# A change to a kernel

A Trainium2 kernel in Tile for eight cores. Each change is traced through the code before it is run; then its result is given, and at the end why.

## The inputs

From the reference program:

~~~python
kernel_name = 'mk_prb_d1_jaxref_r4_27c7b6'
~~~

The reference program's inputs, by name, type and shape, before any split over the cores:

~~~text
L0_attn_x: bfloat16 [4, 1024, 256]
L0_attn_W: bfloat16 [512, 256]
L0_ffn_Wq: bfloat16 [256, 256]
L0_ffn_Wk_c: bfloat16 [256, 64]
L0_ffn_Wv_c: bfloat16 [256, 64]
L0_ffn_Wk: bfloat16 [64, 256]
L0_ffn_Wv: bfloat16 [64, 256]
L0_ffn_Wo: bfloat16 [256, 256]
L0_ffn_W_shared_in: bfloat16 [256, 1024]
L0_ffn_W_shared_out: bfloat16 [512, 256]
L0_ffn_W1_shared: bfloat16 [256, 1024]
L0_ffn_W2_experts: bfloat16 [8, 512, 256]
L0_ffn_Wg_gate: bfloat16 [256, 2]
L0_ffn_We_gate: bfloat16 [256, 8]
L0_ffn_group_bias: bfloat16 [2]
L0_ffn_expert_bias: bfloat16 [8]
L0_ffn_norm1_w: bfloat16 [256]
L0_ffn_norm2_w: bfloat16 [256]
~~~

## The kernel

This version passes the check below. Lines that stand in the diff are not repeated here, as marked.

~~~python
import numpy as np
import concourse.bass as bass
import concourse.tile as tile
from concourse import mybir
BF = mybir.dt.bfloat16
HF = mybir.dt.float16
F32 = mybir.dt.float32
ALU = mybir.AluOpType
ACTF = mybir.ActivationFunctionType
AX = mybir.AxisListType
SHIFT2 = 30.0
def input_shard_spec():
    return {"L0_attn_x": (("core_a", "core_b"), None, None)}
def _tables():
    inv = 1.0 / 10000.0 ** (np.arange(0, 16, 2, dtype=np.float64) / 16)
    pos = np.arange(1024, dtype=np.float64)
    ang = pos[:, None] * inv[None, :]
    sin, cos = np.sin(ang), np.cos(ang)
    c16 = np.repeat(cos, 2, axis=1).T
    sgn = np.where(np.arange(16) % 2 == 0, -1.0, 1.0)[:, None]
    s16 = np.repeat(sin, 2, axis=1).T * sgn
    tk, tq = [], []
    for h in range(2):
        own = np.concatenate([np.arange(128) + 128 * (2 * i + h) for i in range(4)])
        oth = np.concatenate([np.arange(128) + 128 * (2 * i + 1 - h) for i in range(4)])
        order = np.concatenate([own, oth])
        t = np.concatenate([c16[:, order], s16[:, order]], 0)
        tk.append(np.tile(t, (4, 1)))
        cq = np.tile(c16[:, own], (8, 1)) * 0.25
        sq = np.tile(s16[:, own], (8, 1)) * 0.25
        tq.append(np.stack([cq, sq], 1))
    tk = np.stack(tk).astype(np.float16)
    tq = np.stack(tq).astype(np.float16)
    k = np.arange(128)
    tri = (k[:, None] <= k[None, :]).astype(np.float16)
    msk = np.stack([np.stack([tri, np.full((128, 128), float(h))], 1) for h in range(2)]).astype(np.float16)
    return tk, tq, msk
def kernel(tc, ins, outs):
    nc = tc.nc
    out = outs[0]
    I = {k.replace("L0_", ""): v for k, v in ins.items()}
    tk_np, tq_np, msk_np = _tables()
    d_tk = nc.inline_tensor(tk_np, name="tabk")
    d_tq = nc.inline_tensor(tq_np, name="tabq")
    d_msk = nc.inline_tensor(msk_np, name="maskd")
# ... lines 46 to 62 stand in the diff
        x = I["attn_x"][0].rearrange("(i t p) d -> t p i d", t=2, p=128)
# ... lines 64 to 115 stand in the diff
        kd = wkab[0:64, :, 1, :].rearrange("p h (e t) -> p h e t", t=2)
        nc.vector.tensor_copy(kd[:, :, :, 0], wk_s[:, :, :, 1])
        nc.vector.tensor_copy(kd[:, :, :, 1], wk_s[:, :, :, 0])
        wqa = cst.tile([128, 32, 2, 16], BF, name="wqa")
        wqb = cst.tile([128, 32, 2, 16], BF, name="wqb")
        wq_v = wq_n[:].rearrange("p k (h e) -> p (k h) e", e=16)
        wq_s = wq_n[:].rearrange("p k (h e t) -> p (k h) e t", e=8, t=2)
        for dup in range(2):
            nc.gpsimd.tensor_copy(wqa[:, :, dup, :], wq_v)
            qd = wqb[:, :, dup, :].rearrange("p h (e t) -> p h e t", t=2)
            nc.gpsimd.tensor_copy(qd[:, :, :, 0], wq_s[:, :, :, 1])
            nc.gpsimd.tensor_copy(qd[:, :, :, 1], wq_s[:, :, :, 0])
# ... lines 128 to 139 stand in the diff
            nc.gpsimd.tensor_tensor(o, t[:], mh[:, 0:n], op=ALU.pow)
        xn = cst.tile([128, 8, 256], HF, name="xn")
# ... lines 142 to 406 stand in the diff
~~~

## The check

Each version is built for the chip and then run in the instruction-level simulator with its race detector on. The run must end, and the outputs must be finite and agree with the reference within bounds. A version can fail by a data race, a semaphore race, a deadlock, NaN or inf, wrong values, a read of memory that it has not written, or a refusal by the build. The simulator fills memory that was never written with NaN and refuses most reads of bytes that still belong to an earlier tile. Tile gives a tile its slot at its first write; tiles of one tag take their slots in the order in which the code first writes them, while other ready work may be reordered; a deadlock over slots is found when the kernel is built.

## Change 1, to the kernel above

~~~diff
--- before.py
+++ after.py
@@ -46,17 +46,28 @@
     d_idh = nc.inline_tensor(np.eye(128, dtype=np.float16), name="ident16")
     d_idf = nc.inline_tensor(np.eye(128, dtype=np.float32), name="ident32")
     tl = (np.arange(4)[None, :] < np.arange(4)[:, None]).astype(np.float32)
-    d_tl = nc.inline_tensor(np.broadcast_to(tl.reshape(1, 16), (128, 16)).copy(), name="trilow")
+    d_tl = nc.inline_tensor(np.broadcast_to(tl.reshape(1, 1, 16), (128, 2, 16)).copy(), name="trilow")
     from contextlib import ExitStack
     with ExitStack() as es:
         cst = es.enter_context(tc.sbuf_pool(name="cst", bufs=1))
         work = es.enter_context(tc.sbuf_pool(name="work", bufs=2))
-        pp = es.enter_context(tc.sbuf_pool(name="pp", bufs=4))
-        ps_sc = es.enter_context(tc.psum_pool(name="ps_sc", bufs=2))
-        ps_pv = es.enter_context(tc.psum_pool(name="ps_pv", bufs=1))
-        ps_mm = es.enter_context(tc.psum_pool(name="ps_mm", bufs=3))
+        pp = es.enter_context(tc.sbuf_pool(name="pp", bufs=7))
+        ps = es.enter_context(tc.psum_pool(name="ps", bufs=1))
+        uid = [0]
+        def bank(b, shape, dt, nm, nb=1):
+            uid[0] += 1
+            return ps.tile(shape, dt, offset=2048 * b, name=f"{nm}_{uid[0]}")
+        free_banks = [7, 6, 5, 4, 3, 2, 1, 0]
+        rot = [0]
         def mm_tile(shape, dt=F32, nm="mm"):
-            return ps_mm.tile(shape, dt, tag="mm", name=nm)
+            b = free_banks[rot[0] % len(free_banks)]
+            rot[0] += 1
+            return bank(b, shape, dt, nm)
+        sc_rot = [0]
+        def sc_tile():
+            b = 2 * (sc_rot[0] % 3)
+            sc_rot[0] += 1
+            return bank(b, [128, 2, 512], F32, "sc")
         pid = nc.sync.partition_id()
         h = nc.sync.snap(pid % 2, min_val=0, max_val=1)
         ho = nc.sync.snap(1 - h, min_val=0, max_val=1)
@@ -64,52 +75,63 @@
         x_all = cst.tile([128, 8, 256], BF, name="x_all")
         nc.sync.dma_start(out=x_all[:, 0:4, :], in_=x[bass.ds(h, 1)].squeeze(0))
         nc.sync.dma_start(out=x_all[:, 4:8, :], in_=x[bass.ds(ho, 1)].squeeze(0))
+        kp = lambda a: a.rearrange("(k p) c -> p k c", p=128)
         idh = cst.tile([128, 128], HF, name="idh")
         nc.scalar.dma_start(out=idh[:], in_=d_idh[:, :])
         wkvc = cst.tile([128, 2, 128], BF, name="wkvc")
-        nc.scalar.dma_start(out=wkvc[:, :, 0:64], in_=I["ffn_Wk_c"][:, :].rearrange("(k p) c -> p k c", p=128))
-        nc.scalar.dma_start(out=wkvc[:, :, 64:128], in_=I["ffn_Wv_c"][:, :].rearrange("(k p) c -> p k c", p=128))
+        nc.scalar.dma_start(out=wkvc[:, :, 0:64], in_=kp(I["ffn_Wk_c"][:, :]))
+        nc.scalar.dma_start(out=wkvc[:, :, 64:128], in_=kp(I["ffn_Wv_c"][:, :]))
         wk_n = cst.tile([64, 256], BF, name="wk_n")
         nc.scalar.dma_start(out=wk_n[:], in_=I["ffn_Wk"][:, :])
         wq_n = cst.tile([128, 2, 256], BF, name="wq_n")
-        nc.scalar.dma_start(out=wq_n[:], in_=I["ffn_Wq"][:, :].rearrange("(k p) c -> p k c", p=128))
-        wv = cst.tile([128, 256], BF, name="wv")
-        nc.gpsimd.memset(wv[0:64, :], 0.0)
-        nc.gpsimd.dma_start(out=wv[64:128, :], in_=I["ffn_Wv"][:, :])
+        nc.scalar.dma_start(out=wq_n[:], in_=kp(I["ffn_Wq"][:, :]))
         tk = cst.tile([128, 1024], HF, name="tk")
         nc.sync.dma_start(out=tk[:], in_=d_tk[bass.ds(h, 1), :, :].squeeze(0))
         tq = cst.tile([128, 2, 512], HF, name="tq")
         nc.sync.dma_start(out=tq[:], in_=d_tq[bass.ds(h, 1), :, :, :].squeeze(0))
+        wv = cst.tile([128, 256], BF, name="wv")
+        nc.vector.memset(wv[0:64, :], 0.0)
+        nc.scalar.dma_start(out=wv[64:128, :], in_=I["ffn_Wv"][:, :])
         msk = cst.tile([128, 2, 128], HF, name="msk")
         nc.sync.dma_start(out=msk[:], in_=d_msk[bass.ds(h, 1), :, :, :].squeeze(0))
         idf = cst.tile([128, 128], F32, name="idf")
-        nc.gpsimd.dma_start(out=idf[:], in_=d_idf[:, :])
+        nc.sync.dma_start(out=idf[:], in_=d_idf[:, :])
         w_at = cst.tile([128, 4, 256], BF, name="w_at")
-        nc.gpsimd.dma_start(out=w_at[:], in_=I["attn_W"][:, :].rearrange("(k p) c -> p k c", p=128))
+        nc.sync.dma_start(out=w_at[:], in_=kp(I["attn_W"][:, :]))
         wo = cst.tile([128, 2, 256], BF, name="wo")
-        nc.gpsimd.dma_start(out=wo[:], in_=I["ffn_Wo"][:, :].rearrange("(k p) c -> p k c", p=128))
+        nc.sync.dma_start(out=wo[:], in_=kp(I["ffn_Wo"][:, :]))
         n1 = cst.tile([128, 256], BF, name="n1")
-        nc.gpsimd.dma_start(out=n1[:], in_=I["ffn_norm1_w"][:].partition_broadcast(128))
+        nc.sync.dma_start(out=n1[:], in_=I["ffn_norm1_w"][:].partition_broadcast(128))
         n2 = cst.tile([128, 256], BF, name="n2")
-        nc.gpsimd.dma_start(out=n2[:], in_=I["ffn_norm2_w"][:].partition_broadcast(128))
+        nc.sync.dma_start(out=n2[:], in_=I["ffn_norm2_w"][:].partition_broadcast(128))
         gw = cst.tile([128, 2, 10], BF, name="gw")
-        nc.gpsimd.dma_start(out=gw[:, :, 0:2], in_=I["ffn_Wg_gate"][:, :].rearrange("(k p) c -> p k c", p=128))
-        nc.gpsimd.dma_start(out=gw[:, :, 2:10], in_=I["ffn_We_gate"][:, :].rearrange("(k p) c -> p k c", p=128))
+        nc.sync.dma_start(out=gw[:, :, 0:2], in_=kp(I["ffn_Wg_gate"][:, :]))
+        nc.sync.dma_start(out=gw[:, :, 2:10], in_=kp(I["ffn_We_gate"][:, :]))
         gb = cst.tile([128, 10], BF, name="gb")
-        nc.gpsimd.dma_start(out=gb[:, 0:2], in_=I["ffn_group_bias"][:].partition_broadcast(128))
-        nc.gpsimd.dma_start(out=gb[:, 2:10], in_=I["ffn_expert_bias"][:].partition_broadcast(128))
-        trl = cst.tile([128, 16], F32, name="trl")
-        nc.gpsimd.dma_start(out=trl[:], in_=d_tl[:, :])
+        nc.sync.dma_start(out=gb[:, 0:2], in_=I["ffn_group_bias"][:].partition_broadcast(128))
+        nc.sync.dma_start(out=gb[:, 2:10], in_=I["ffn_expert_bias"][:].partition_broadcast(128))
+        trl = cst.tile([128, 2, 16], F32, name="trl")
+        nc.sync.dma_start(out=trl[:], in_=d_tl[:, :, :])
         win = cst.tile([128, 2, 2, 1024], BF, name="win")
-        nc.sync.dma_start(out=win[:, :, 0, :], in_=I["ffn_W_shared_in"][:, :].rearrange("(k p) c -> p k c", p=128))
-        nc.sync.dma_start(out=win[:, :, 1, :], in_=I["ffn_W1_shared"][:, :].rearrange("(k p) c -> p k c", p=128))
+        nc.sync.dma_start(out=win[:, :, 0, :], in_=kp(I["ffn_W_shared_in"][:, :]))
+        nc.sync.dma_start(out=win[:, :, 1, :], in_=kp(I["ffn_W1_shared"][:, :]))
         wso = cst.tile([128, 4, 256], BF, name="wso")
-        nc.sync.dma_start(out=wso[:], in_=I["ffn_W_shared_out"][:, :].rearrange("(k p) c -> p k c", p=128))
+        nc.sync.dma_start(out=wso[:], in_=kp(I["ffn_W_shared_out"][:, :]))
         w2 = cst.tile([128, 4, 8, 256], BF, name="w2")
         for e in range(8):
-            nc.sync.dma_start(out=w2[:, :, e, :], in_=I["ffn_W2_experts"][e].rearrange("(k p) c -> p k c", p=128))
+            nc.sync.dma_start(out=w2[:, :, e, :], in_=kp(I["ffn_W2_experts"][e]))
+        V = cst.tile([128, 8, 16, 32], HF, name="V")
+        nc.gpsimd.memset(V[:, :, :, 16:32].rearrange("p s h e -> p (s h) e"), 1.0)
+        mh = cst.tile([128, 4], F32, name="mh")
+        nc.gpsimd.memset(mh[:], -0.5)
+        sh_neg = cst.tile([128, 1], F32, name="sh_neg")
+        nc.vector.memset(sh_neg[:], -SHIFT2)
+        onesb = cst.tile([128, 1], BF, name="onesb")
+        nc.vector.memset(onesb[:], 1.0)
+        idb = cst.tile([128, 128], BF, name="idb")
+        nc.vector.tensor_copy(idb[:], idh[:])
         wkab = cst.tile([128, 16, 2, 16], BF, name="wkab")
-        nc.gpsimd.memset(wkab[64:128], 0.0)
+        nc.vector.memset(wkab[64:128], 0.0)
         wk_v = wk_n[:].rearrange("p (h e) -> p h e", e=16)
         wk_s = wk_n[:].rearrange("p (h e t) -> p h e t", e=8, t=2)
         nc.vector.tensor_copy(wkab[0:64, :, 0, :], wk_v)
@@ -128,12 +150,6 @@
         wqa_f = wqa[:].rearrange("p (k h) t e -> p k (h t e)", k=2)
         wqb_f = wqb[:].rearrange("p (k h) t e -> p k (h t e)", k=2)
         wkab_f = wkab[:].rearrange("p h t e -> p (h t e)")
-        n1s = cst.tile([128, 256], F32, name="n1s")
-        nc.gpsimd.tensor_scalar(n1s[:], n1[:], 16.0, None, op0=ALU.mult)
-        n2s = cst.tile([128, 256], F32, name="n2s")
-        nc.gpsimd.tensor_scalar(n2s[:], n2[:], 16.0, None, op0=ALU.mult)
-        mh = cst.tile([128, 4], F32, name="mh")
-        nc.gpsimd.memset(mh[:], -0.5)
         def rsqrt(o, i, eps, n):
             t = work.tile([128, n], F32, name=f"rt{n}")
             nc.gpsimd.tensor_scalar(t[:], i, eps, None, op0=ALU.add)
@@ -142,265 +158,344 @@
         xnT = cst.tile([128, 2, 1024], HF, name="xnT")
         mv = cst.tile([128, 8, 2], F32, name="mv")
         rs = cst.tile([128, 8], F32, name="rs")
+        nb = cst.tile([128, 8], F32, name="nb")
         for g in range(2):
+            sl = slice(4 * g, 4 * g + 4)
             for s in range(4 * g, 4 * g + 4):
                 st = work.tile([128, 6], F32, name="st")
                 nc.vector.bn_stats(st[:], x_all[:, s, :])
                 nc.vector.bn_aggr(mv[:, s, :], st[:])
-            rsqrt(rs[:, 4 * g:4 * g + 4], mv[:, 4 * g:4 * g + 4, 1], 1e-5, 4)
+            rsqrt(rs[:, sl], mv[:, sl, 1], 1e-5, 4)
+        for g in range(2):
+            sl = slice(4 * g, 4 * g + 4)
+            nc.vector.scalar_tensor_tensor(nb[:, sl], mv[:, sl, 0], -1.0, rs[:, sl], op0=ALU.mult, op1=ALU.mult)
             for s in range(4 * g, 4 * g + 4):
-                nc.vector.tensor_scalar(xn[:, s, :], x_all[:, s, :], mv[:, s, 0:1], rs[:, s:s + 1], op0=ALU.subtract, op1=ALU.mult)
+                if s % 2 == 0:
+                    nc.vector.tensor_scalar(xn[:, s, :], x_all[:, s, :], mv[:, s, 0:1], rs[:, s:s + 1], op0=ALU.subtract, op1=ALU.mult)
+                else:
+                    nc.scalar.activation(xn[:, s, :], x_all[:, s, :], ACTF.Identity, bias=nb[:, s:s + 1], scale=rs[:, s:s + 1])
             for k in range(2):
                 tp = mm_tile([128, 4, 128], HF, "tp")
                 for j in range(4):
                     nc.tensor.transpose(tp[:, j, :], xn[:, 4 * g + j, k * 128:(k + 1) * 128], idh[:])
-                nc.vector.tensor_copy(xnT[:, k, 512 * g:512 * g + 512], tp[:].rearrange("p a b -> p (a b)"))
+                dst = xnT[:, k, 512 * g:512 * g + 512]
+                if k == 0:
+                    nc.vector.tensor_copy(dst, tp[:].rearrange("p a b -> p (a b)"))
+                else:
+                    nc.scalar.copy(dst, tp[:].rearrange("p a b -> p (a b)"))
         kvcT = cst.tile([128, 1024], HF, name="kvcT")
         for g in range(2):
             p = mm_tile([128, 512], F32, "kvp")
             for k in range(2):
                 nc.tensor.matmul(p[:], lhsT=wkvc[:, k, :], rhs=xnT[:, k, 512 * g:512 * g + 512], start=(k == 0), stop=(k == 1))
-            nc.vector.tensor_copy(kvcT[:, 512 * g:512 * g + 512], p[:])
+            if g == 0:
+                nc.vector.tensor_copy(kvcT[:, 512 * g:512 * g + 512], p[:])
+            else:
+                nc.scalar.copy(kvcT[:, 512 * g:512 * g + 512], p[:])
         kT = [cst.tile([128, 1024], HF, name=f"kT{c}") for c in range(4)]
         qT = [cst.tile([128, 512], HF, name=f"qT{c}") for c in range(4)]
-        V = cst.tile([128, 8, 16, 32], HF, name="V")
-        nc.gpsimd.memset(V[:], 1.0)
-        def kproj(c):
-            for g in range(2):
-                p = mm_tile([128, 512], F32, "kp")
-                nc.tensor.matmul(p[:], lhsT=wkab_f[:, c * 128:(c + 1) * 128], rhs=kvcT[:, 512 * g:512 * g + 512], start=True, stop=True)
-                nc.vector.tensor_mul(kT[c][:, 512 * g:512 * g + 512], p[:], tk[:, 512 * g:512 * g + 512])
-        def qproj(c):
-            u = []
-            for i, wf in enumerate((wqa_f, wqb_f)):
-                p = mm_tile([128, 512], F32, "qp")
-                for k in range(2):
-                    nc.tensor.matmul(p[:], lhsT=wf[:, k, c * 128:(c + 1) * 128], rhs=xnT[:, k, 0:512], start=(k == 0), stop=(k == 1))
-                t = work.tile([128, 512], F32, name=f"qr{i}")
-                nc.vector.tensor_mul(t[:], p[:], tq[:, i, :])
-                u.append(t)
-            nc.gpsimd.tensor_add(qT[c][:], u[0][:], u[1][:])
-        def vproj():
-            for s2 in range(4):
-                p = mm_tile([128, 2, 256], F32, "vp")
-                for j in range(2):
-                    s = 2 * s2 + j
-                    nc.tensor.matmul(p[:, j, :], lhsT=kvcT[:, s * 128:(s + 1) * 128], rhs=wv[:], start=True, stop=True)
-                nc.vector.tensor_copy(
-                    V[:, 2 * s2:2 * s2 + 2, :, 0:16].rearrange("p s h e -> p (s h) e"),
-                    p[:].rearrange("p s (h e) -> p (s h) e", e=16))
+        def kproj(c, g):
+            p = mm_tile([128, 512], F32, "kp")
+            nc.tensor.matmul(p[:], lhsT=wkab_f[:, c * 128:(c + 1) * 128], rhs=kvcT[:, 512 * g:512 * g + 512], start=True, stop=True)
+            nc.vector.tensor_mul(kT[c][:, 512 * g:512 * g + 512], p[:], tk[:, 512 * g:512 * g + 512])
+        qu = {}
+        def qproj(c, i):
+            wf = (wqa_f, wqb_f)[i]
+            p = mm_tile([128, 512], F32, "qp")
+            for k in range(2):
+                nc.tensor.matmul(p[:], lhsT=wf[:, k, c * 128:(c + 1) * 128], rhs=xnT[:, k, 0:512], start=(k == 0), stop=(k == 1))
+            t = work.tile([128, 512], F32, name=f"qr{i}")
+            nc.vector.tensor_mul(t[:], p[:], tq[:, i, :])
+            qu[c, i] = t
+            if i == 1:
+                (nc.vector if c == 0 else nc.gpsimd).tensor_add(qT[c][:], qu[c, 0][:], t[:])
+        def vproj(s2, eng):
+            p = mm_tile([128, 2, 256], F32, "vp")
+            for j in range(2):
+                s = 2 * s2 + j
+                nc.tensor.matmul(p[:, j, :], lhsT=kvcT[:, s * 128:(s + 1) * 128], rhs=wv[:], start=True, stop=True)
+            o = V[:, 2 * s2:2 * s2 + 2, :, 0:16].rearrange("p s h e -> p (s h) e")
+            i = p[:].rearrange("p s (h e) -> p (s h) e", e=16)
+            if eng == 0:
+                nc.vector.tensor_copy(o, i)
+            else:
+                nc.scalar.copy(o, i)
         lchk = cst.tile([128, 4, 17], F32, name="lchk")
-        sh_neg = cst.tile([128, 1], F32, name="sh_neg")
-        nc.vector.memset(sh_neg[:], -SHIFT2)
-        def attn_chunk(c, q0, N, o_sb):
-            nk = 512 // N
-            pv = ps_pv.tile([128, 512], F32, name="pv")
-            for kk in range(8 // nk):
-                for jp in range(2):
-                    sc = ps_sc.tile([128, 2, 512], F32, tag="sc", name="sc")
-                    for u in range(nk):
-                        s = kk * nk + u
-                        for jj in range(2):
-                            r = 32 * (2 * jp + jj)
-                            nc.tensor.matmul(sc[:, jj, u * N:(u + 1) * N],
-                                             lhsT=kT[c][r:r + 32, s * 128:(s + 1) * 128],
-                                             rhs=qT[c][r:r + 32, q0:q0 + N], start=True, stop=True,
-                                             tile_position=(r, 0))
-                    P = pp.tile([128, 2, 512], BF, name="P")
-                    nc.scalar.activation(P[:], sc[:], ACTF.Exp, bias=sh_neg[:])
-                    for u in range(nk):
-                        s = kk * nk + u
-                        for jj in range(2):
-                            j = 2 * jp + jj
-                            nc.tensor.matmul(pv[32 * j:32 * j + 32, 0:N], lhsT=V[:, s, 4 * c + j, :],
-                                             rhs=P[:, jj, u * N:(u + 1) * N], start=(s == 0), stop=(s == 7),
-                                             tile_position=(0, 32 * j))
-            nc.vector.tensor_copy(o_sb[:, c, 0:N], pv[:, 0:N])
+        n1s = cst.tile([128, 256], F32, name="n1s")
+        n2s = cst.tile([128, 256], F32, name="n2s")
         base = cst.tile([128, 4, 256], F32, name="base")
         w1T = cst.tile([128, 2, 256], BF, name="w1T")
-        onesb = cst.tile([128, 1], BF, name="onesb")
-        nc.vector.memset(onesb[:], 1.0)
-        idb = cst.tile([128, 128], BF, name="idb")
-        nc.vector.tensor_copy(idb[:], idh[:])
-        def attn1():
-            GT = cst.tile([128, 2, 512], HF, name="GT")
+        GT = cst.tile([128, 2, 512], HF, name="GT")
+        oT1 = cst.tile([128, 2, 512], BF, name="oT1")
+        P1 = [cst.tile([128, 2, (4 - j) * 128], BF, name=f"P1_{j}") for j in range(4)]
+        res = cst.tile([128, 4, 256], BF, name="res")
+        def a1_g(m):
+            p = mm_tile([128, 512], F32, "gp")
+            for k in range(2):
+                nc.tensor.matmul(p[:], lhsT=w_at[:, k, m * 128:(m + 1) * 128], rhs=xnT[:, k, 0:512], start=(k == 0), stop=(k == 1))
+            nc.vector.tensor_copy(GT[:, m, :], p[:])
+        def a1_w():
+            tp = mm_tile([128, 2, 2, 128], BF, "wtp")
             for m in range(2):
-                p = mm_tile([128, 512], F32, "gp")
+                for e in range(2):
+                    nc.tensor.transpose(tp[:, m, e, :], w_at[:, 2 + e, m * 128:(m + 1) * 128], idb[:])
+            nc.vector.tensor_copy(w1T[:], tp[:].rearrange("p m a b -> p m (a b)"))
+        def a1_s(j):
+            N = (4 - j) * 128
+            sc = sc_tile()
+            for o in range(2):
+                s = j + 4 * o
                 for k in range(2):
-                    nc.tensor.matmul(p[:], lhsT=w_at[:, k, m * 128:(m + 1) * 128], rhs=xnT[:, k, 0:512], start=(k == 0), stop=(k == 1))
-                nc.vector.tensor_copy(GT[:, m, :], p[:])
+                    nc.tensor.matmul(sc[:, o, 0:N], lhsT=xnT[:, k, s * 128:(s + 1) * 128], rhs=GT[:, k, j * 128:512], start=(k == 0), stop=(k == 1))
+            nc.scalar.activation(P1[j][:], sc[:, :, 0:N], ACTF.Exp)
+            nc.gpsimd.tensor_mul(P1[j][:, :, 0:128], P1[j][:, :, 0:128], msk[:])
+        def a1_o(m):
+            p = mm_tile([128, 512], F32, "op")
+            for j in range(4):
+                for o in range(2):
+                    nc.tensor.matmul(p[:, j * 128:512], lhsT=xn[:, j + 4 * o, m * 128:(m + 1) * 128], rhs=P1[j][:, o, :],
+                                     start=(j == 0 and o == 0), stop=(j == 3 and o == 1))
+            nc.vector.tensor_copy(oT1[:, m, :], p[:])
+        def a1_f(i):
+            p = mm_tile([128, 512], F32, "lp")
+            for j in range(i + 1):
+                for o in range(2):
+                    nc.tensor.matmul(p[:, 256:257], lhsT=P1[j][:, o, (i - j) * 128:(i - j + 1) * 128], rhs=onesb[:],
+                                     start=(j == 0 and o == 0), stop=(j == i and o == 1))
             for m in range(2):
-                tp = mm_tile([128, 2, 128], BF, "wtp")
-                for e in range(2):
-                    nc.tensor.transpose(tp[:, e, :], w_at[:, 2 + e, m * 128:(m + 1) * 128], idb[:])
-                nc.vector.tensor_copy(w1T[:, m, :], tp[:].rearrange("p a b -> p (a b)"))
-            P1 = []
-            for j in range(4):
-                N = (4 - j) * 128
-                sc = ps_sc.tile([128, 2, 512], F32, tag="sc", name="sc1")
-                for o in range(2):
-                    s = j + 4 * o
+                nc.tensor.matmul(p[:, 0:256], lhsT=oT1[:, m, i * 128:(i + 1) * 128], rhs=w1T[:, m, :], start=(m == 0), stop=(m == 1))
+            nc.vector.tensor_copy(lchk[:, i, 16:17], p[:, 256:257])
+            li = work.tile([128, 1], F32, name="li")
+            nc.vector.reciprocal(li[:], lchk[:, i, 16:17])
+            nc.vector.scalar_tensor_tensor(base[:, i, :], p[:, 0:256], li[:], xn[:, i, :], op0=ALU.mult, op1=ALU.add)
+            nc.gpsimd.tensor_add(base[:, i, :], base[:, i, :], x_all[:, i, :])
+        ob = {}
+        pvt = {}
+        Ps = {}
+        def s_batch(n):
+            b, r = divmod(n, 8)
+            c, kk = divmod(r, 2)
+            scs = [sc_tile(), sc_tile()]
+            for u in range(4):
+                s = kk * 4 + u
+                for j in range(4):
+                    nc.tensor.matmul(scs[j // 2][:, j % 2, u * 128:(u + 1) * 128],
+                                     lhsT=kT[c][32 * j:32 * j + 32, s * 128:(s + 1) * 128],
+                                     rhs=qT[c][32 * j:32 * j + 32, b * 128:(b + 1) * 128], start=True, stop=True,
+                                     tile_position=(32 * j, 0))
+            for jp in range(2):
+                P = pp.tile([128, 2, 512], BF, name="P")
+                nc.scalar.activation(P[:], scs[jp][:], ACTF.Exp, bias=sh_neg[:])
+                Ps[n, jp] = P
+        def pv_batch(n):
+            b, r = divmod(n, 8)
+            c, kk = divmod(r, 2)
+            if r == 0:
+                pvt[b] = bank(6, [128, 4, 128], F32, "pv")
+            for u in range(4):
+                s = kk * 4 + u
+                for j in range(4):
+                    nc.tensor.matmul(pvt[b][32 * j:32 * j + 32, c, :], lhsT=V[:, s, 4 * c + j, :],
+                                     rhs=Ps[n, j // 2][:, j % 2, u * 128:(u + 1) * 128], start=(s == 0), stop=(s == 7),
+                                     tile_position=(0, 32 * j))
+            if r == 7:
+                ob[b] = work.tile([128, 4, 128], F32, name="ob")
+                nc.vector.tensor_copy(ob[b][:], pvt[b][:])
+        D = [dict() for _ in range(4)]
+        def t_pt(t):
+            d = D[t]
+            pt = mm_tile([128, 4, 128], F32, "pt")
+            for c in range(4):
+                nc.tensor.transpose(pt[:, c, :], ob[t][:, c, :], idf[:])
+            ov = pt[:].rearrange("p c (j e) -> p (c j) e", e=32)
+            nc.vector.tensor_copy(lchk[:, t, 0:16], ov[:, :, 16])
+            li = work.tile([128, 16], F32, name="li2")
+            nc.vector.reciprocal(li[:], lchk[:, t, 0:16])
+            d["on"] = work.tile([128, 256], HF, name="on")
+            nc.vector.tensor_mul(d["on"][:].rearrange("p (h e) -> p h e", e=16), ov[:, :, 0:16],
+                                 li[:].unsqueeze(2).to_broadcast([128, 16, 16]))
+        def t_tp(t):
+            d = D[t]
+            tp = mm_tile([128, 2, 128], HF, "tp2")
+            for k in range(2):
+                nc.tensor.transpose(tp[:, k, :], d["on"][:, k * 128:(k + 1) * 128], idh[:])
+            d["onT"] = work.tile([128, 2, 128], HF, name="onT")
+            nc.vector.tensor_copy(d["onT"][:], tp[:])
+        def t_sa(t):
+            d = D[t]
+            sa = mm_tile([128, 256], F32, "sa")
+            for k in range(2):
+                nc.tensor.matmul(sa[:], lhsT=d["onT"][:, k, :], rhs=wo[:, k, :], start=(k == 0), stop=(k == 1))
+            y = work.tile([128, 256], F32, name="y")
+            nc.vector.tensor_add(y[:], sa[:], xn[:, t, :])
+            ss = work.tile([128, 1], F32, name="ss")
+            sq = work.tile([128, 256], F32, name="sq")
+            nc.vector.scalar_tensor_tensor(sq[:], y[:], 1.0, y[:], op0=ALU.mult, op1=ALU.mult, accum_out=ss[:])
+            rr = work.tile([128, 1], F32, name="rr")
+            rsqrt(rr[:], ss[:], 256e-6, 1)
+            d["x1"] = work.tile([128, 256], HF, name="x1")
+            nc.vector.scalar_tensor_tensor(d["x1"][:], y[:], rr[:], n1s[:], op0=ALU.mult, op1=ALU.mult)
+        def t_xt(t):
+            d = D[t]
+            tp = mm_tile([128, 2, 128], HF, "tp3")
+            for k in range(2):
+                nc.tensor.transpose(tp[:, k, :], d["x1"][:, k * 128:(k + 1) * 128], idh[:])
+            d["x1T"] = work.tile([128, 2, 128], HF, name="x1T")
+            nc.vector.tensor_copy(d["x1T"][:], tp[:])
+        def t_gate(t):
+            d = D[t]
+            gp = mm_tile([128, 10], F32, "gp2")
+            for k in range(2):
+                nc.tensor.matmul(gp[:], lhsT=d["x1T"][:, k, :], rhs=gw[:, k, :], start=(k == 0), stop=(k == 1))
+            lg = work.tile([128, 10], F32, name="lg")
+            nc.vector.tensor_add(lg[:], gp[:], gb[:])
+            el = lg[:, 2:10].rearrange("p (g e) -> p g e", g=2)
+            mg = work.tile([128, 2], F32, name="mg")
+            nc.vector.tensor_reduce(mg[:], el, axis=AX.X, op=ALU.max)
+            ev = work.tile([128, 10], F32, name="ev")
+            evg = ev[:, 0:8].rearrange("p (g e) -> p g e", g=2)
+            nc.vector.tensor_sub(evg, el, mg[:].unsqueeze(2).to_broadcast([128, 2, 4]))
+            gd = work.tile([128, 2], F32, name="gd")
+            nc.gpsimd.tensor_sub(gd[:, 0:1], lg[:, 0:1], lg[:, 1:2])
+            nc.gpsimd.tensor_sub(gd[:, 1:2], lg[:, 1:2], lg[:, 0:1])
+            nc.vector.tensor_tensor(ev[:, 8:10], gd[:], gd[:, 0:2][:, ::-1], op=ALU.min) if False else None
+            nc.vector.tensor_scalar(ev[:, 8:10], gd[:], gd[:, 0:1], gd[:, 1:2], op0=ALU.min, op1=ALU.min)
+            ex = work.tile([128, 10], F32, name="ex")
+            nc.scalar.activation(ex[:], ev[:], ACTF.Exp)
+            exg = ex[:, 0:8].rearrange("p (g e) -> p g e", g=2)
+            es_ = work.tile([128, 2], F32, name="es_")
+            nc.vector.tensor_reduce(es_[:], exg, axis=AX.X, op=ALU.add)
+            dn = work.tile([128, 2], F32, name="dn")
+            nc.vector.scalar_tensor_tensor(dn[:], ex[:, 8:10], 1.0, es_[:], op0=ALU.add, op1=ALU.mult)
+            nc.vector.reciprocal(dn[:], dn[:])
+            gs = work.tile([128, 2], F32, name="gs")
+            nc.gpsimd.tensor_scalar(gs[:, 0:1], gd[:, 0:1], 0.0, None, op0=ALU.is_ge)
+            nc.gpsimd.tensor_scalar(gs[:, 1:2], gd[:, 1:2], 0.0, None, op0=ALU.is_gt)
+            gq = work.tile([128, 2], F32, name="gq")
+            nc.vector.scalar_tensor_tensor(gq[:], gs[:], 0.5, dn[:], op0=ALU.mult, op1=ALU.mult)
+            a = evg.unsqueeze(3).to_broadcast([128, 2, 4, 4])
+            b = evg.unsqueeze(2).to_broadcast([128, 2, 4, 4])
+            c1 = work.tile([128, 2, 4, 4], F32, name="c1")
+            c2 = work.tile([128, 2, 16], F32, name="c2")
+            nc.vector.tensor_tensor(c1[:], b, a, op=ALU.is_gt)
+            nc.vector.tensor_tensor(c2[:].rearrange("p g (a b) -> p g a b", a=4), b, a, op=ALU.is_equal)
+            nc.vector.tensor_mul(c2[:], c2[:], trl[:])
+            nc.vector.tensor_add(c1[:].rearrange("p g a b -> p g (a b)"), c1[:].rearrange("p g a b -> p g (a b)"), c2[:])
+            rk = work.tile([128, 8], F32, name="rk")
+            nc.vector.tensor_reduce(rk[:].rearrange("p (g e) -> p g e", g=2), c1[:], axis=AX.X, op=ALU.add)
+            we = work.tile([128, 8], F32, name="we")
+            nc.vector.scalar_tensor_tensor(we[:], rk[:], 1.5, ex[:, 0:8], op0=ALU.is_lt, op1=ALU.mult)
+            weg = we[:].rearrange("p (g e) -> p g e", g=2)
+            nc.vector.tensor_mul(weg, weg, gq[:].unsqueeze(2).to_broadcast([128, 2, 4]))
+            d["we"] = we
+        def t_in(t, m, i2):
+            d = D[t]
+            if "hT" not in d:
+                d["hT"] = work.tile([128, 2, 4, 128], HF, name="hT")
+            p = mm_tile([128, 2, 2, 128], F32, "hp")
+            for ii in range(2):
+                i = 2 * i2 + ii
+                for ab in range(2):
                     for k in range(2):
-                        nc.tensor.matmul(sc[:, o, 0:N], lhsT=xnT[:, k, s * 128:(s + 1) * 128], rhs=GT[:, k, j * 128:512], start=(k == 0), stop=(k == 1))
-                P = cst.tile([128, 2, N], BF, name=f"P1_{j}")
-                nc.scalar.activation(P[:], sc[:, :, 0:N], ACTF.Exp)
-                nc.vector.tensor_mul(P[:, :, 0:128], P[:, :, 0:128], msk[:])
-                P1.append(P)
-            oT = cst.tile([128, 2, 512], BF, name="oT")
+                        nc.tensor.matmul(p[:, ii, ab, :], lhsT=win[:, k, m, ab * 512 + i * 128: ab * 512 + (i + 1) * 128], rhs=d["x1T"][:, k, :],
+                                         start=(k == 0), stop=(k == 1))
+            th = work.tile([128, 2, 128], F32, name="th")
+            nc.scalar.activation(th[:], p[:, :, 0, :], ACTF.Tanh, scale=0.5)
+            nc.vector.scalar_tensor_tensor(th[:], th[:], 1.0, p[:, :, 0, :], op0=ALU.add, op1=ALU.mult)
+            nc.vector.tensor_mul(d["hT"][:, m, 2 * i2:2 * i2 + 2, :], th[:], p[:, :, 1, :])
+        def t_so(t):
+            d = D[t]
+            d["acc"] = work.tile([128, 256], F32, name="acc")
+            p = mm_tile([128, 256], F32, "so")
+            for i in range(4):
+                nc.tensor.matmul(p[:], lhsT=d["hT"][:, 0, i, :], rhs=wso[:, i, :], start=(i == 0), stop=(i == 3))
+            nc.vector.scalar_tensor_tensor(d["acc"][:], p[:], 0.5, d["x1"][:], op0=ALU.mult, op1=ALU.add)
+        def t_ex(t, e2):
+            d = D[t]
+            acc = d["acc"]
+            p = mm_tile([128, 2, 256], F32, "ep")
+            for i in range(4):
+                nc.tensor.matmul(p[:].rearrange("p a b -> p (a b)"), lhsT=d["hT"][:, 1, i, :],
+                                 rhs=w2[:, i, 2 * e2:2 * e2 + 2, :].rearrange("p a b -> p (a b)"), start=(i == 0), stop=(i == 3))
+            for e in range(2):
+                ee = 2 * e2 + e
+                nc.vector.scalar_tensor_tensor(acc[:], p[:, e, :], d["we"][:, ee:ee + 1], acc[:], op0=ALU.mult, op1=ALU.add)
+            if e2 == 3:
+                t_fin(t)
+        every = [cst.tile([128, 8, 256], BF, name=f"every{i}") for i in range(4)]
+        cc = es.enter_context(tc.collective(replica_groups=[list(range(8))], shared_outs=[e[:] for e in every], sems=4))
+        ov_out = out.rearrange("b (i h p) d -> i p b h d", h=2, p=128)
+        def t_fin(t):
+            acc = D[t]["acc"]
+            ss = work.tile([128, 1], F32, name="ss2")
+            sq = work.tile([128, 256], F32, name="sq2")
+            nc.vector.scalar_tensor_tensor(sq[:], acc[:], 1.0, acc[:], op0=ALU.mult, op1=ALU.mult, accum_out=ss[:])
+            rr = work.tile([128, 1], F32, name="rr2")
+            rsqrt(rr[:], ss[:], 256e-6, 1)
+            nc.vector.scalar_tensor_tensor(acc[:], acc[:], rr[:], n2s[:], op0=ALU.mult, op1=ALU.mult)
+            nc.vector.tensor_add(res[:, t, :], acc[:], base[:, t, :])
+            inc = cc.remote_dma_broadcast_einops(every[t][:], res[:, t, :], remote_sem=cc.sems[t], repeat="R p f -> S p R f")
+            cc.wait_inc(cc.sems[t], inc, acquire=[every[t][:]])
+            for b in range(4):
+                nc.sync.dma_start(out=ov_out[t, :, b], in_=every[t][:, 2 * b:2 * b + 2, :])
+        from functools import partial as F
+        with tc.manual_schedule(engines={mybir.EngineType.PE, mybir.EngineType.Activation}):
+            kproj(0, 0)
+            qproj(0, 0)
+            qproj(0, 1)
+            kproj(0, 1)
+            for s2 in range(4):
+                vproj(s2, s2 % 2)
+            nc.gpsimd.tensor_scalar(n1s[:], n1[:], 16.0, None, op0=ALU.mult)
+            nc.gpsimd.tensor_scalar(n2s[:], n2[:], 16.0, None, op0=ALU.mult)
+            free_banks[:] = [7]
+            experts = lambda t: [F(t_so, t)] + [F(t_ex, t, e) for e in range(4)]
+            stages = lambda t: {3: F(t_pt, t), 5: F(t_tp, t), 7: F(t_sa, t), 10: F(t_xt, t), 11: F(t_gate, t),
+                                12: F(t_in, t, 0, 0), 13: F(t_in, t, 0, 1), 14: F(t_in, t, 1, 0), 15: F(t_in, t, 1, 1)}
+            slots = {}
+            b0 = []
+            for c in range(1, 4):
+                b0 += [F(kproj, c, 0), F(kproj, c, 1), F(qproj, c, 0), F(qproj, c, 1)]
+            b0 += [F(a1_g, 0), F(a1_g, 1), a1_w]
+            for i, f in enumerate(b0):
+                slots[0, i] = f
+            extra = [[F(a1_s, 0), F(a1_s, 1), F(a1_s, 2), F(a1_s, 3), F(a1_o, 0), F(a1_o, 1), F(a1_f, 0)],
+                     experts(0) + [F(a1_f, 1), F(a1_f, 2)],
+                     experts(1) + [F(a1_f, 3)]]
+            for b in range(1, 4):
+                st = stages(b - 1)
+                for k, f in st.items():
+                    slots[b, k] = f
+                rest = [i for i in range(16) if i not in st]
+                for i, f in zip(rest, extra[b - 1]):
+                    slots[b, i] = f
+            s_batch(0)
+            for n in range(32):
+                b, r = divmod(n, 8)
+                if n < 31:
+                    s_batch(n + 1)
+                if (b, 2 * r) in slots:
+                    slots[b, 2 * r]()
+                if n >= 1:
+                    pv_batch(n - 1)
+                if (b, 2 * r + 1) in slots:
+                    slots[b, 2 * r + 1]()
+            pv_batch(31)
+            free_banks[:] = [7, 0, 1, 2, 3, 4, 5]
+            ex2 = experts(2)
+            t_pt(3)
+            ex2[0]()
+            t_tp(3)
+            ex2[1]()
+            t_sa(3)
+            ex2[2]()
+            ex2[3]()
+            t_xt(3)
+            t_gate(3)
             for m in range(2):
-                p = mm_tile([128, 512], F32, "op")
-                for j in range(4):
-                    for o in range(2):
-                        nc.tensor.matmul(p[:, j * 128:512], lhsT=xn[:, j + 4 * o, m * 128:(m + 1) * 128], rhs=P1[j][:, o, :],
-                                         start=(j == 0 and o == 0), stop=(j == 3 and o == 1))
-                nc.vector.tensor_copy(oT[:, m, :], p[:])
-            for i in range(4):
-                p = mm_tile([128, 512], F32, "lp")
-                for j in range(i + 1):
-                    for o in range(2):
-                        nc.tensor.matmul(p[:, 256:257], lhsT=P1[j][:, o, (i - j) * 128:(i - j + 1) * 128], rhs=onesb[:],
-                                         start=(j == 0 and o == 0), stop=(j == i and o == 1))
-                nc.vector.tensor_copy(lchk[:, i, 16:17], p[:, 256:257])
-                li = work.tile([128, 1], F32, name="li")
-                nc.vector.reciprocal(li[:], lchk[:, i, 16:17])
-                for m in range(2):
-                    nc.tensor.matmul(p[:, 0:256], lhsT=oT[:, m, i * 128:(i + 1) * 128], rhs=w1T[:, m, :], start=(m == 0), stop=(m == 1))
-                nc.vector.scalar_tensor_tensor(base[:, i, :], p[:, 0:256], li[:], xn[:, i, :], op0=ALU.mult, op1=ALU.add)
-                nc.gpsimd.tensor_add(base[:, i, :], base[:, i, :], x_all[:, i, :])
-        res = cst.tile([128, 4, 256], BF, name="res")
-        def post(tiles, o_sb):
-            T = len(tiles)
-            N = 128 * T
-            x1 = work.tile([128, T, 256], HF, name="x1")
-            x1T = work.tile([128, 2, N], HF, name="x1T")
-            for ti, t in enumerate(tiles):
-                pt = mm_tile([128, 4, 128], F32, "pt")
-                for c in range(4):
-                    nc.tensor.transpose(pt[:, c, :], o_sb[:, c, ti * 128:(ti + 1) * 128], idf[:])
-                ov = pt[:].rearrange("p c (j e) -> p (c j) e", e=32)
-                nc.vector.tensor_copy(lchk[:, t, 0:16], ov[:, :, 16])
-                li = work.tile([128, 16], F32, name="li2")
-                nc.vector.reciprocal(li[:], lchk[:, t, 0:16])
-                on = work.tile([128, 256], HF, name="on")
-                nc.vector.tensor_mul(on[:].rearrange("p (h e) -> p h e", e=16), ov[:, :, 0:16],
-                                     li[:].unsqueeze(2).to_broadcast([128, 16, 16]))
-                tp = mm_tile([128, 2, 128], HF, "tp2")
-                for k in range(2):
-                    nc.tensor.transpose(tp[:, k, :], on[:, k * 128:(k + 1) * 128], idh[:])
-                onT = work.tile([128, 2, 128], HF, name="onT")
-                nc.vector.tensor_copy(onT[:], tp[:])
-                sa = mm_tile([128, 256], F32, "sa")
-                for k in range(2):
-                    nc.tensor.matmul(sa[:], lhsT=onT[:, k, :], rhs=wo[:, k, :], start=(k == 0), stop=(k == 1))
-                y = work.tile([128, 256], F32, name="y")
-                nc.vector.tensor_add(y[:], sa[:], xn[:, t, :])
-                ss = work.tile([128, 1], F32, name="ss")
-                sq = work.tile([128, 256], F32, name="sq")
-                nc.vector.scalar_tensor_tensor(sq[:], y[:], 1.0, y[:], op0=ALU.mult, op1=ALU.mult, accum_out=ss[:])
-                rr = work.tile([128, 1], F32, name="rr")
-                rsqrt(rr[:], ss[:], 256e-6, 1)
-                nc.vector.scalar_tensor_tensor(x1[:, ti, :], y[:], rr[:], n1s[:], op0=ALU.mult, op1=ALU.mult)
-                tp = mm_tile([128, 2, 128], HF, "tp3")
-                for k in range(2):
-                    nc.tensor.transpose(tp[:, k, :], x1[:, ti, k * 128:(k + 1) * 128], idh[:])
-                nc.vector.tensor_copy(x1T[:, :, ti * 128:(ti + 1) * 128], tp[:])
-            gp = mm_tile([128, T, 10], F32, "gp2")
-            for ti in range(T):
-                for k in range(2):
-                    nc.tensor.matmul(gp[:, ti, :], lhsT=x1T[:, k, ti * 128:(ti + 1) * 128], rhs=gw[:, k, :], start=(k == 0), stop=(k == 1))
-            lg = work.tile([128, T, 10], F32, name="lg")
-            nc.vector.tensor_add(lg[:], gp[:], gb[:].unsqueeze(1).to_broadcast([128, T, 10]))
-            mg = work.tile([128, T, 2], F32, name="mg")
-            el = lg[:, :, 2:10].rearrange("p t (g e) -> p t g e", g=2)
-            nc.vector.tensor_reduce(mg[:], el, axis=AX.X, op=ALU.max)
-            ev = work.tile([128, T, 2, 4], F32, name="ev")
-            nc.vector.tensor_sub(ev[:], el, mg[:].unsqueeze(3).to_broadcast([128, T, 2, 4]))
-            gd = work.tile([128, T, 2], F32, name="gd")
-            nc.vector.tensor_sub(gd[:, :, 0], lg[:, :, 0], lg[:, :, 1])
-            nc.vector.tensor_sub(gd[:, :, 1], lg[:, :, 1], lg[:, :, 0])
-            gt = work.tile([128, T, 2], F32, name="gt")
-            nc.scalar.activation(gt[:], gd[:], ACTF.Tanh, scale=0.5)
-            ex = work.tile([128, T, 2, 4], F32, name="ex")
-            nc.scalar.activation(ex[:], ev[:], ACTF.Exp)
-            es_ = work.tile([128, T, 2], F32, name="es_")
-            nc.vector.tensor_reduce(es_[:], ex[:], axis=AX.X, op=ALU.add)
-            nc.vector.reciprocal(es_[:], es_[:])
-            gs = work.tile([128, T, 2], F32, name="gs")
-            nc.vector.tensor_scalar(gs[:, :, 0], gd[:, :, 0], 0.0, None, op0=ALU.is_ge)
-            nc.vector.tensor_scalar(gs[:, :, 1], gd[:, :, 1], 0.0, None, op0=ALU.is_gt)
-            gq = work.tile([128, T, 2], F32, name="gq")
-            nc.vector.scalar_tensor_tensor(gq[:], gt[:], 1.0, gs[:], op0=ALU.add, op1=ALU.mult)
-            nc.vector.scalar_tensor_tensor(gq[:], gq[:], 0.25, es_[:], op0=ALU.mult, op1=ALU.mult)
-            rk = work.tile([128, T, 2, 4], F32, name="rk")
-            for ti in range(T):
-                a = ev[:, ti].unsqueeze(3).to_broadcast([128, 2, 4, 4])
-                b = ev[:, ti].unsqueeze(2).to_broadcast([128, 2, 4, 4])
-                c1 = work.tile([128, 2, 4, 4], F32, name="c1")
-                c2 = work.tile([128, 2, 4, 4], F32, name="c2")
-                nc.vector.tensor_tensor(c1[:], b, a, op=ALU.is_gt)
-                nc.vector.tensor_tensor(c2[:], b, a, op=ALU.is_equal)
-                for g in range(2):
-                    nc.vector.tensor_mul(c2[:, g], c2[:, g], trl[:].rearrange("p (a b) -> p a b", a=4))
-                nc.vector.tensor_add(c1[:], c1[:], c2[:])
-                nc.vector.tensor_reduce(rk[:, ti], c1[:], axis=AX.X, op=ALU.add)
-            we = work.tile([128, T, 2, 4], F32, name="we")
-            nc.vector.scalar_tensor_tensor(we[:].rearrange("p t g e -> p (t g e)"), rk[:].rearrange("p t g e -> p (t g e)"), 1.5,
-                                           ex[:].rearrange("p t g e -> p (t g e)"), op0=ALU.is_lt, op1=ALU.mult)
-            nc.vector.tensor_mul(we[:], we[:], gq[:].unsqueeze(3).to_broadcast([128, T, 2, 4]))
-            hT = work.tile([128, 2, 4, N], HF, name="hT")
-            for m in range(2):
-                for i in range(4):
-                    p = mm_tile([128, 2, N], F32, "hp")
-                    for ab in range(2):
-                        for k in range(2):
-                            nc.tensor.matmul(p[:, ab, :], lhsT=win[:, k, m, ab * 512 + i * 128: ab * 512 + (i + 1) * 128], rhs=x1T[:, k, :],
-                                             start=(k == 0), stop=(k == 1))
-                    th = work.tile([128, N], F32, name="th")
-                    nc.scalar.activation(th[:], p[:, 0, :], ACTF.Tanh, scale=0.5)
-                    nc.vector.scalar_tensor_tensor(th[:], th[:], 1.0, p[:, 0, :], op0=ALU.add, op1=ALU.mult)
-                    nc.vector.tensor_mul(hT[:, m, i, :], th[:], p[:, 1, :])
-            for ti, t in enumerate(tiles):
-                acc = work.tile([128, 256], F32, name="acc")
-                p = mm_tile([128, 256], F32, "so")
-                for i in range(4):
-                    nc.tensor.matmul(p[:], lhsT=hT[:, 0, i, ti * 128:(ti + 1) * 128], rhs=wso[:, i, :], start=(i == 0), stop=(i == 3))
-                nc.vector.scalar_tensor_tensor(acc[:], p[:], 0.5, x1[:, ti, :], op0=ALU.mult, op1=ALU.add)
-                for e2 in range(4):
-                    p = mm_tile([128, 2, 256], F32, "ep")
-                    for i in range(4):
-                        nc.tensor.matmul(p[:].rearrange("p a b -> p (a b)"), lhsT=hT[:, 1, i, ti * 128:(ti + 1) * 128],
-                                         rhs=w2[:, i, 2 * e2:2 * e2 + 2, :].rearrange("p a b -> p (a b)"), start=(i == 0), stop=(i == 3))
-                    for e in range(2):
-                        ee = 2 * e2 + e
-                        nc.vector.scalar_tensor_tensor(acc[:], p[:, e, :], we[:, ti, ee // 4, ee % 4:ee % 4 + 1], acc[:], op0=ALU.mult, op1=ALU.add)
-                ss = work.tile([128, 1], F32, name="ss2")
-                sq = work.tile([128, 256], F32, name="sq2")
-                nc.vector.scalar_tensor_tensor(sq[:], acc[:], 1.0, acc[:], op0=ALU.mult, op1=ALU.mult, accum_out=ss[:])
-                rr = work.tile([128, 1], F32, name="rr2")
-                rsqrt(rr[:], ss[:], 256e-6, 1)
-                nc.vector.scalar_tensor_tensor(acc[:], acc[:], rr[:], n2s[:], op0=ALU.mult, op1=ALU.mult)
-                nc.vector.tensor_add(res[:, t, :], acc[:], base[:, t, :])
-        kproj(0)
-        qproj(0)
-        vproj()
-        oA = cst.tile([128, 4, 256], F32, name="oA")
-        oB = cst.tile([128, 4, 256], F32, name="oB")
-        for c in range(4):
-            attn_chunk(c, 0, 256, oA)
-            if c < 3:
-                kproj(c + 1)
-                qproj(c + 1)
-        attn1()
-        for c in range(4):
-            attn_chunk(c, 256, 256, oB)
-        post((0, 1), oA)
-        post((2, 3), oB)
-        every = cst.tile([128, 8, 4, 256], BF, name="every")
-        with tc.collective(replica_groups=[list(range(8))], shared_outs=[every[:]], sems=1) as cc:
-            (recv,) = cc.sems
-            inc = cc.remote_dma_broadcast_einops(every[:].rearrange("p r i d -> p r (i d)"), res[:].rearrange("p i d -> p (i d)"), remote_sem=recv, repeat="R p f -> S p R f")
-            cc.wait_inc(recv, inc, acquire=[every[:]])
-        ov = out.rearrange("b (i h p) d -> i p b h d", h=2, p=128)
-        for i in range(4):
-            for b in range(4):
-                nc.sync.dma_start(out=ov[i, :, b], in_=every[:, 2 * b:2 * b + 2, i, :])
+                for i2 in range(2):
+                    t_in(3, m, i2)
+                    if m == 0 and i2 == 0:
+                        ex2[4]()
+            for f in experts(3):
+                f()
~~~

### Trace

1. The hunks, in order.
 - `d_tl` becomes [128, 2, 16], matching `trl`.
 - The PSUM pools become one pool `ps`. `bank(b, ...)` places a tile at `offset=2048 * b`. `mm_tile` rotates over `free_banks`. `sc_tile` rotates over bank pairs 0-1, 2-3 and 4-5. `pp` goes to 7 buffers.
 - Loads move from the gpsimd queue to sync and scalar. `V`, `mh`, `sh_neg`, `onesb` and `idb` move up, and `V` is memset only in columns 16:32.
 - `n1s`, `n2s` move into the scheduled part. LayerNorm is split between vector and scalar through a new `nb`.
 - `kproj`, `qproj`, `vproj`, `attn1` and `post` are cut into pieces. `s_batch` and `pv_batch` replace `attn_chunk`.
 - Four `every` tiles and four collective semaphores replace one of each.
 - A `manual_schedule` on PE and Activation interleaves the pieces through `slots`.

2. Loads and constants. Is every new name written before its first read? `nb[:, sl]` is written by `scalar_tensor_tensor` before `activation(... bias=nb[:, s:s + 1] ...)`. `idb` is copied from `idh`, whose load stands above it. `mh` is memset before `rsqrt` is first called. Wv goes to `wv[64:128]` and the memset covers `wv[0:64]`. These close.

3. `V`. The memset covers e = 16:32. `vproj(s2, s2 % 2)` for s2 = 0..3 covers slots 0-7 with e = 0:16, all heads. `pv_batch` reads `V[:, s, 4 * c + j, :]`, all 32 columns, and its first call comes after the four `vproj` calls. Closed.

4. PSUM sizes. `sc` is [128, 2, 512] F32, 4096 bytes, two banks. `hp` is 2·2·128·4 = 2048 bytes. `pv` is 4·128·4 = 2048 bytes in bank 6. `wtp` is 1024 bytes. Before the loop `free_banks` has all eight banks; in the loop it has only 7; in the tail it has 7, 0..5, and bank 6 stays out. No tile exceeds its place.

5. Accumulation in `pvt[b]`. Does `start=(s == 0)` for chunk c clear a group still open? The Trainium skill's PSUM page states that a first matmul clears the bits of the whole bank on the quadrants it writes, and not the data. In quadrant j the order is c = 0, s = 0..7, then c = 1, s = 0..7. Only one group is open per quadrant at a time, and finished sums keep their data. Closed. `a1_f` likewise finishes column 256 before starting columns 0:256.

6. Slots of `P`. At trip n the issued order is `s_batch(n + 1)`, then `pv_batch(n - 1)`. Live pairs are n-1, n, n+1, six tiles out of 7. The P tiles of n+1 reuse slots whose `pv_batch` is already earlier on PE. No cycle. Score pairs: s_batch(n + 1) needs exps of batches n-1 and n, earlier on Activation. Closed.

7. The PE order inside `manual_schedule`, by hand. Before the loop: `kproj(0, 0)`, `qproj(0, 0)`, `qproj(0, 1)`, `kproj(0, 1)`, `vproj`, then `s_batch(0)`. This fills `kT[0]` and `qT[0]` only. The list `b0` is built by `b0 += [F(kproj, c, 0), F(kproj, c, 1), F(qproj, c, 0), F(qproj, c, 1)]`, so:
 - (0,0) and (0,1) are kproj(1, ·); (0,2) and (0,3) are qproj(1, ·);
 - (0,4) and (0,5) are kproj(2, ·); (0,6) and (0,7) are qproj(2, ·);
 - (0,8) to (0,11) are the same for c = 3; (0,12) to (0,14) are `a1_g` twice and `a1_w`.

8. Trip n = 0: `s_batch(1)`, with `divmod(1, 2)` = (0, 1), reads `kT[0]` and `qT[0]`. Then slots (0,0) and (0,1) write `kT[1]` in full. Trip n = 1, r = 1: the first call is `s_batch(2)`. Here b = 0, r = 2 and `c, kk = divmod(2, 2)` = (1, 0). Its matmuls read `kT[c][32 * j:32 * j + 32, ...]`, written at n = 0, and `rhs=qT[c][32 * j:32 * j + 32, b * 128:(b + 1) * 128]`, which is `qT[1]`.

9. Is `qT[1]` written by then? Its only writer is `(nc.vector if c == 0 else nc.gpsimd).tensor_add(qT[c][:], qu[c, 0][:], t[:])` with c = 1 and i = 1, which is slot (0,3). That slot is called by `if (b, 2 * r + 1) in slots` at n = 1, at the end of the trip, after `s_batch(2)`. Slot (0,2) only fills `qr0`. So the read of `qT[1]` stands in program order before its first write.

10. Could a later write be ordered ahead? Dependencies follow the order in which the code issues accesses, so the later `tensor_add` becomes a write after the read. PE is also held to the written order by `manual_schedule`, and the `qp` matmuls feeding that add come after `s_batch(2)` on PE. Nothing can bring the write forward. No memset of `qT` is printed: `qT = [cst.tile(...)]` only names it.

11. The pattern repeats. At n = 3, `s_batch(4)` reads `qT[2]`, whose qproj pieces are slots (0,6) and (0,7) of the same trip. At n = 5, `s_batch(6)` reads `qT[3]`, with its qproj in slots (0,10) and (0,11), again called afterwards. Later blocks find all of `qT` written.

12. The rest, briefly. `t_pt(0)` is at n = 9, after `pv_batch(7)` at n = 8 has set `ob[0]`. `x1`, `hT` and `we` of tile t are last read in block t + 2 and first replaced by tile t + 2 after that; two buffers serve. In `t_gate` the subexpression guarded by `if False` is never run; `ev[:, 8:10]` becomes min(gd0, gd1) = -|difference|, and `0.5 / (1 + e)` matches the former gate with its 0.25·(1 + tanh). Each `every[t]` has its own semaphore and acquire before the output `dma_start` calls. None of these yields an earlier failure.

13. Weighing. The fault in steps 8 and 9 is certain on every schedule: the score matmul of head chunk 1 takes `qT[1]` before any instruction has written it. It is met in the second trip of the main loop. Whether the builder stops on a tile with no slot yet or the simulator meets unwritten bytes (NaN), the cause is a read before the first write. A slot deadlock at build is the next likeliest form; NaN is behind that. The forecast is a read of memory never written.

Verdict before the run: it reads memory that it has not written, or goes out of bounds (chance of passing: 4 in 100).

### Result

The version read memory that it had not written, or went out of bounds.

~~~text
concourse.bass_interp.WorkerFailure: Worker process crashed during simulation: 1 (exit code 1), 2 (exit code 1), 3 (exit code 1), 4 (exit code 1), 5 (exit code 1), 6 (exit code 1), 7 (exit code 1), 8 (exit code 1)
Worker 1 raised RuntimeError: Attempt to read data for sbuf tensor qT1_267 (id: 55) accessed memory that's uninitialized
(The other workers' errors are in this exception's `raised`, and on stderr.)
~~~

## Trying a fix

Steps 8 and 9 found this fault: the message's `qT1_267` is `qT[1]`, read by `s_batch(2)` before slot (0,3). Step 11's reads share it. Two slots cannot hold chunk 1's projections, so they must precede the loop, which moves chunks 2 and 3 four slots earlier.

~~~diff
--- before.py
+++ after.py
@@ -447,4 +447,8 @@
             for s2 in range(4):
                 vproj(s2, s2 % 2)
+            kproj(1, 0)
+            kproj(1, 1)
+            qproj(1, 0)
+            qproj(1, 1)
             nc.gpsimd.tensor_scalar(n1s[:], n1[:], 16.0, None, op0=ALU.mult)
             nc.gpsimd.tensor_scalar(n2s[:], n2[:], 16.0, None, op0=ALU.mult)
@@ -455,5 +459,5 @@
             slots = {}
             b0 = []
-            for c in range(1, 4):
+            for c in range(2, 4):
                 b0 += [F(kproj, c, 0), F(kproj, c, 1), F(qproj, c, 0), F(qproj, c, 1)]
             b0 += [F(a1_g, 0), F(a1_g, 1), a1_w]
~~~

Chunk 1 is complete before `s_batch(0)`. Chunk 2 takes slots 0 to 3, done at n = 1 before `s_batch(4)` at n = 3; chunk 3 takes slots 4 to 7, done at n = 3 before `s_batch(6)` at n = 5. Four more tiles rotate over the eight banks, each with its reader issued. No tile is added to SBUF. The main risk is a later fault in the gate, tail or sends that the first one hid. Chance of passing: 83 in 100.

The patched version passed the check.

The run confirms that the patched version passes the check; it was not run on a chip. The patch cures the fault and gives up only the overlap of chunk 1's four projections with the first score batches. "Two slots cannot hold" and "must precede the loop" are too strong: slots 0 and 1 could call two pieces each. Or `kproj(1, 0)` alone could move before the loop, with both `qproj` pieces in slots 0 and 1 and `kproj(1, 1)` in slot 2; chunks 2 and 3 would then also need their `qproj` pieces ahead of their second `kproj`. No run tested the latter.

## Why change 1 failed

A value must be written before it is read; the rule follows from the code and the message. Before the change the lines were protected by program order: `qproj(c + 1)` was called before the next `attn_chunk`. A chip would be harmed by the failing version: those matmuls would use leftover SBUF bytes as queries, so the results would be wrong (not run).

The trace in hindsight. The forecast before the run was right; steps 8 and 9 decided it, and step 11's recount holds for chunks 2 and 3. Step 13 left open whether the build would refuse, deadlock over slots or let the simulator meet the bytes; the result settles that the program was built and the simulated read was refused. Step 6 leaves out that `a1_s` also takes `sc_tile` slots; the patched version, which keeps those calls, closes that doubt for the check. The trace claimed no second fault, and the patched version showed none.

To carry over. When a software-pipelined loop issues the next batch ahead of filler slots, compute for each operand the trip whose early call first reads it, and check that every call that writes the part read comes before that call, in an earlier trip or before the loop.
